# Longer unrolled lead-in for the expert-block software pipeline, and an extra completion wait in the sequential recurrence fallback

A Trainium2 kernel in raw Bass, reviewed for correctness before it was run.

## The reference

~~~python
import numpy as np
import jax
import jax.numpy as jnp
def _softmax(x, axis=-1):
    return jax.nn.softmax(x, axis=axis)
def _gelu(x):
    return jax.nn.gelu(x, approximate=True)
def _silu(x):
    return jax.nn.silu(x)
def _sigmoid(x):
    return jax.nn.sigmoid(x)
def _layernorm(x, axis=-1, eps=1e-05):
    m = jnp.mean(x, axis=axis, keepdims=True)
    v = jnp.var(x, axis=axis, keepdims=True)
    return (x - m) / jnp.sqrt(v + eps)
def _scatter_add(tgt, idx, src, axis=0):
    return tgt.at[idx].add(src)
def _segment_sum(src, seg, n):
    return jax.ops.segment_sum(src, seg, n)
kernel_name = 'mk_lm_tower_d1_tok_ids512_r4_99c064'
def setup_inputs(seed: int=0):
    np.random.seed(seed)
    _w = jnp.asarray
    def _rec_inputs():
        import jax
        import jax.numpy as jnp
        _rk = jax.random.key(seed)
        x = jax.random.randint(jax.random.fold_in(_rk, 1), (4, 512), 0, 12564, jnp.int32)
        return x
    x = _rec_inputs()
    def _L0_tok_setup():
        import jax, jax.numpy as jnp
        import numpy as np
        VOCAB = 50257
        PROJ_DIM = 128
        B, S = (8, 1024)
        key = jax.random.key(seed)
        kx, kw = jax.random.split(key)
        x = jax.random.randint(kx, (B, S), 0, VOCAB)
        W = jax.random.normal(kw, (PROJ_DIM, VOCAB), dtype=jnp.float32) * 0.02
        return {'x': x, 'W': W}
    _L0_tok_all = _L0_tok_setup()
    _L0_tok_in = {k: v for k, v in _L0_tok_all.items() if k in ('W',)}
    del _L0_tok_all
    def _L0_attn_setup():
        import jax, jax.numpy as jnp
        import numpy as np
        BATCH, SEQ, DIN, H, DOUT = (8, 512, 128, 128, 128)
        def _ssm(x, A, B, C):
            xb = jnp.einsum('btd,hd->bth', x, B)
            s0 = jnp.zeros((x.shape[0], A.shape[0]), dtype=x.dtype)
            def step(s, xb_t):
                s = jnp.tanh(s @ A.T + xb_t)
                return (s, s)
            _, states = jax.lax.scan(step, s0, jnp.swapaxes(xb, 0, 1))
            states = jnp.swapaxes(states, 0, 1)
            return jnp.einsum('bth,oh->bto', states, C)
        key = jax.random.key(seed)
        ks = jax.random.split(key, 8)
        s = 1.0 / np.sqrt(H)
        return {'x': jax.random.normal(ks[0], (BATCH, SEQ, DIN), dtype=jnp.float32), 'A': jax.random.normal(ks[1], (H, H), dtype=jnp.float32) * s, 'B': jax.random.normal(ks[2], (H, DIN), dtype=jnp.float32) * s, 'C': jax.random.normal(ks[3], (H, H), dtype=jnp.float32) * s, 'Wg': jax.random.normal(ks[4], (H, H), dtype=jnp.float32) * s, 'bg': jnp.zeros((H,), dtype=jnp.float32), 'Wo': jax.random.normal(ks[5], (DOUT, H), dtype=jnp.float32) * s, 'bo': jnp.zeros((DOUT,), dtype=jnp.float32)}
    _L0_attn_all = _L0_attn_setup()
    _L0_attn_in = {k: v for k, v in _L0_attn_all.items() if k in ('A', 'B', 'C', 'Wg', 'bg', 'Wo', 'bo')}
    del _L0_attn_all
    def _L0_ffn_setup():
        import jax, jax.numpy as jnp
        import numpy as np
        E = 8
        K = 1
        D = 128
        I = 512
        B, T = (2, 512)
        key = jax.random.key(seed)
        ks = jax.random.split(key, 7)
        s = 0.02
        x = jax.random.normal(ks[0], (B, T, D), jnp.float32)
        gate_w = jax.random.normal(ks[1], (E, D), jnp.float32) * s
        w1 = jax.random.normal(ks[2], (E, I, D), jnp.float32) * s
        w2 = jax.random.normal(ks[3], (E, D, I), jnp.float32) * s
        w3 = jax.random.normal(ks[4], (E, I, D), jnp.float32) * s
        sw1 = jax.random.normal(ks[5], (I, D), jnp.float32) * s
        sw2 = jax.random.normal(ks[6], (D, I), jnp.float32) * s
        return {'x': x, 'gate_w': gate_w, 'w1': w1, 'w2': w2, 'w3': w3, 'sw1': sw1, 'sw2': sw2}
    _L0_ffn_all = _L0_ffn_setup()
    _L0_ffn_in = {k: v for k, v in _L0_ffn_all.items() if k in ('gate_w', 'w1', 'w2', 'w3', 'sw1', 'sw2')}
    del _L0_ffn_all
    return {'x': x, 'L0_tok_W': _L0_tok_in['W'], 'L0_attn_A': _L0_attn_in['A'], 'L0_attn_B': _L0_attn_in['B'], 'L0_attn_C': _L0_attn_in['C'], 'L0_attn_Wg': _L0_attn_in['Wg'], 'L0_attn_bg': _L0_attn_in['bg'], 'L0_attn_Wo': _L0_attn_in['Wo'], 'L0_attn_bo': _L0_attn_in['bo'], 'L0_ffn_gate_w': _L0_ffn_in['gate_w'], 'L0_ffn_w1': _L0_ffn_in['w1'], 'L0_ffn_w2': _L0_ffn_in['w2'], 'L0_ffn_w3': _L0_ffn_in['w3'], 'L0_ffn_sw1': _L0_ffn_in['sw1'], 'L0_ffn_sw2': _L0_ffn_in['sw2']}
def reference(x, L0_tok_W, L0_attn_A, L0_attn_B, L0_attn_C, L0_attn_Wg, L0_attn_bg, L0_attn_Wo, L0_attn_bo, L0_ffn_gate_w, L0_ffn_w1, L0_ffn_w2, L0_ffn_w3, L0_ffn_sw1, L0_ffn_sw2):
    import jax
    import jax.numpy as jnp
    def _L0_tok_ref(x, W):
        import jax, jax.numpy as jnp
        import numpy as np
        VOCAB = 50257
        PROJ_DIM = 128
        B, S = (8, 1024)
        return jnp.take(W.T, x, axis=0)
    def _L0_attn_ref(x, A, B, C, Wg, bg, Wo, bo):
        import jax, jax.numpy as jnp
        import numpy as np
        BATCH, SEQ, DIN, H, DOUT = (8, 512, 128, 128, 128)
        def _ssm(x, A, B, C):
            xb = jnp.einsum('btd,hd->bth', x, B)
            s0 = jnp.zeros((x.shape[0], A.shape[0]), dtype=x.dtype)
            def step(s, xb_t):
                s = jnp.tanh(s @ A.T + xb_t)
                return (s, s)
            _, states = jax.lax.scan(step, s0, jnp.swapaxes(xb, 0, 1))
            states = jnp.swapaxes(states, 0, 1)
            return jnp.einsum('bth,oh->bto', states, C)
        h = _ssm(x, A, B, C)
        gated = jax.nn.sigmoid(jnp.einsum('bth,gh->btg', h, Wg) + bg) * h
        return jnp.einsum('bth,oh->bto', gated, Wo) + bo
    def _L0_ffn_ref(x, gate_w, w1, w2, w3, sw1, sw2):
        import jax, jax.numpy as jnp
        import numpy as np
        E = 8
        K = 1
        D = 128
        I = 512
        B, T = (2, 512)
        xf = x.reshape(-1, D)
        logits = xf @ gate_w.T
        wts, idx = jax.lax.top_k(logits, K)
        wts = jax.nn.softmax(wts, axis=-1)
        comb = jnp.einsum('nke,nk->ne', jax.nn.one_hot(idx, E, dtype=xf.dtype), wts)
        h = jax.nn.silu(jnp.einsum('nd,eid->nei', xf, w1)) * jnp.einsum('nd,eid->nei', xf, w3)
        y = jnp.einsum('nei,edi->nd', h * comb[:, :, None], w2)
        y = y + jax.nn.gelu(xf @ sw1.T, approximate=False) @ sw2.T
        return y.reshape(x.shape)
    h = _L0_tok_ref(x, L0_tok_W)
    h = h + _L0_attn_ref(_layernorm(h, axis=-1), L0_attn_A, L0_attn_B, L0_attn_C, L0_attn_Wg, L0_attn_bg, L0_attn_Wo, L0_attn_bo)
    h = h + _L0_ffn_ref(_layernorm(h, axis=-1), L0_ffn_gate_w, L0_ffn_w1, L0_ffn_w2, L0_ffn_w3, L0_ffn_sw1, L0_ffn_sw2)
    return h
_drawn_inputs = setup_inputs
def setup_inputs(seed=0):
    import zlib
    import numpy as np
    out = dict(_drawn_inputs(seed))
    spreads = {'L0_attn_bg': (0.0, 0.1), 'L0_attn_bo': (0.0, 0.1)}
    factors = {}
    for name, (base, spread) in spreads.items():
        noise = np.random.default_rng([zlib.crc32(name.encode()), seed]).standard_normal(out[name].shape)
        drawn = base * np.exp(spread * noise) if base else spread * noise
        out[name] = jnp.asarray(drawn.astype(out[name].dtype))
    for name, factor in factors.items():
        out[name] = (out[name] * factor).astype(out[name].dtype)
    return out
~~~

## The kernel before

This version passed the check below.

~~~python
from contextlib import ExitStack
import numpy as np
import concourse.bass as bass
from concourse import mybir
P = 128
BATCH, SEQ = 4, 512
EXPERTS, INNER = 8, 512
CHUNK = 32
CHUNKS = SEQ // CHUNK
WARM = 48
COLS = CHUNKS * BATCH
PADC = 2 * BATCH
XW = COLS + PADC
STEPS = WARM + CHUNK
MAIN = (1 + WARM) * COLS
TILES = BATCH * SEQ // P
GROUPS = TILES // 4
GC = 4 * P
IC = INNER // P
BLOCKS = TILES + EXPERTS - 1
ROW = P + 2
NO_ROW = 4096
EPS = 1e-5
TOL = 2.0 ** -18
F32 = mybir.dt.float32
I32 = mybir.dt.int32
ALU = mybir.AluOpType
ACT = mybir.ActivationFunctionType
AX = mybir.AxisListType
C_IDENT, C_RANK, C_ONES, C_REV, C_CARRY, C_BLOCK, C_EPS, C_POW = 0, 128, 256, 384, 512, 640, 824, 840
C_END = 856
def shape_constants():
    c = np.zeros((P, C_END), np.float32)
    j = np.arange(P)
    c[:, C_IDENT:C_IDENT + P] = np.eye(P)
    c[:, C_RANK:C_RANK + P] = -(j[:, None] >= j[None, :]).astype(np.float32)
    c[:, C_ONES:C_ONES + P] = 1.0
    c[:, C_REV:C_REV + P] = np.tile(EXPERTS - np.arange(EXPERTS), TILES)
    c[:, C_CARRY:C_CARRY + P] = np.tile(np.arange(TILES) > 0, EXPERTS)
    c[:, C_BLOCK:C_BLOCK + BLOCKS * EXPERTS] = np.repeat(np.arange(BLOCKS), EXPERTS)
    c[:, C_EPS:C_EPS + TILES] = EPS
    c[:, C_POW:C_POW + TILES] = -0.5
    return c
def row_ids():
    q, t = np.arange(P)[:, None], np.arange(TILES)[None, :]
    pos = (q // BATCH % CHUNKS) * CHUNK + 2 * t + q // COLS
    return np.stack([(q % BATCH) * SEQ + pos, t * P + q], -1).astype(np.int32)
def build(nc, tok, ids, consts, emb, sq, bg, bo, gate, w1, w3, w2, sw1, sw2, out, dispatch, resid):
    with ExitStack() as ctx:
        def sb(name, shape, dt=F32):
            return ctx.enter_context(nc.sbuf_tensor(name, shape, dt))
        def sem(name):
            return ctx.enter_context(nc.semaphore(name))
        bank = [ctx.enter_context(nc.psum_tensor(f"bank{i}", [P, 512], F32)) for i in range(8)]
        tok_sb = sb("tok_sb", [P, TILES], I32)
        cst = sb("cst", [P, C_END])
        sq_sb = sb("sq_sb", [P, 5, P])
        bg_sb = sb("bg_sb", [P, 1])
        half_bg = sb("half_bg", [P, 1])
        bo_sb = sb("bo_sb", [P, P])
        gate_sb = sb("gate_sb", [P, EXPERTS])
        w1_sb = sb("w1_sb", [P, EXPERTS * INNER])
        w3_sb = sb("w3_sb", [P, EXPERTS * INNER])
        w2_sb = sb("w2_sb", [P, EXPERTS * INNER])
        sw1_sb = sb("sw1_sb", [P, INNER])
        sw2_sb = sb("sw2_sb", [P, IC, P])
        ident = cst[:, C_IDENT:C_IDENT + P]
        ones = cst[:, C_ONES:C_ONES + P]
        at, bt, ct, wgt, wot = (sq_sb[:, i, :] for i in range(5))
        emb_rows = sb("emb_rows", [P, TILES, P])
        stats = sb("stats", [P, TILES, 6])
        meanvar = sb("meanvar", [P, TILES, 2])
        vareps = sb("vareps", [P, TILES])
        rstd = sb("rstd", [P, TILES])
        norm_rows = sb("norm_rows", [P, TILES, P])
        x_in = sb("x_in", [P, CHUNK * XW])
        states = sb("states", [P, (1 + STEPS) * COLS])
        piece = sb("piece", [P, CHUNK, BATCH])
        diff = sb("diff", [P, COLS - BATCH])
        diff2 = sb("diff2", [P, COLS - BATCH])
        close = sb("close", [P, COLS - BATCH])
        close_row = sb("close_row", [P, 1])
        agree = sb("agree", [1, 1])
        agree_i = sb("agree_i", [1, 1], I32)
        resid_bo = sb("resid_bo", [P, TILES, P])
        hid = sb("hid", [P, 2, GC])
        gate_t = sb("gate_t", [P, 2, GC])
        gated = sb("gated", [P, 2, GC])
        attn_out = sb("attn_out", [P, TILES, P])
        stats2 = sb("stats2", [P, TILES, 6])
        meanvar2 = sb("meanvar2", [P, TILES, 2])
        vareps2 = sb("vareps2", [P, TILES])
        rstd2 = sb("rstd2", [P, TILES])
        rows = sb("rows", [P, TILES, ROW])
        x_ffn = sb("x_ffn", [P, TILES * P])
        ET = EXPERTS * TILES
        top = sb("top", [P, TILES])
        is_top = sb("is_top", [P, ET])
        rev_top = sb("rev_top", [P, ET])
        first_rev = sb("first_rev", [P, TILES])
        onehot = sb("onehot", [P, ET])
        upto = sb("upto", [P, ET])
        place = sb("place", [P, ET])
        place_all = sb("place_all", [P, ET])
        place_own = sb("place_own", [P, ET])
        blocks_i0 = sb("blocks_i0", [P, EXPERTS], I32)
        blocks_i = sb("blocks_i", [P, EXPERTS], I32)
        blocks_end = sb("blocks_end", [P, EXPERTS])
        blocks_start = sb("blocks_start", [P, EXPERTS])
        slot_f = sb("slot_f", [P, TILES])
        slot_i = sb("slot_i", [P, TILES], I32)
        past = sb("past", [1, BLOCKS * EXPERTS])
        block_expert_f = sb("block_expert_f", [1, BLOCKS])
        block_expert = sb("block_expert", [1, BLOCKS], I32)
        fill = sb("fill", [P, ROW])
        ids_all = sb("ids_all", [P, BLOCKS, 2])
        act_sh = sb("act_sh", [P, 2, IC, GC])
        base = sb("base", [P, TILES, P])
        xblk = sb("xblk", [P, 2, P])
        xblk_t = sb("xblk_t", [P, 2, P])
        silu = sb("silu", [P, 2, INNER])
        prod = sb("prod", [P, 2, INNER])
        prod_t = sb("prod_t", [P, 2, INNER])
        idb = [sb(f"idb{i}", [P, 2], I32) for i in range(2)]
        res_blk = [sb(f"res_blk{i}", [P, P]) for i in range(2)]
        out_blk = [sb(f"out_blk{i}", [P, P]) for i in range(2)]
        tok_in, small_in, weights_in = sem("tok_in"), sem("small_in"), sem("weights_in")
        sh_weights_in = sem("sh_weights_in")
        ids_in, filled, fill_stored = sem("ids_in"), sem("filled"), sem("fill_stored")
        gathered = [sem(f"gathered{g}") for g in range(GROUPS)]
        dve_step, pool_step = sem("dve_step"), sem("pool_step")
        var_ready, rstd_ready, norm_ready = sem("var_ready"), sem("rstd_ready"), sem("norm_ready")
        norm_turned, x_ready, pads_zero = sem("norm_turned"), sem("x_ready"), sem("pads_zero")
        pre_ready, state_ready = sem("pre_ready"), sem("state_ready")
        close_ready, close_turned, agree_ready = sem("close_ready"), sem("close_turned"), sem("agree_ready")
        seq_pre, seq_state, seq_kept = sem("seq_pre"), sem("seq_state"), sem("seq_kept")
        bg_ready, resid_ready = sem("bg_ready"), sem("resid_ready")
        c_done, hid_ready, wg_done, tanh_ready, gated_ready, wo_done, attn_ready = (
            sem(n) for n in ("c_done", "hid_ready", "wg_done", "tanh_ready", "gated_ready", "wo_done", "attn_ready"))
        var2_ready, rstd2_ready, rows_ready, rows_turned, xffn_ready, logits_done = (
            sem(n) for n in ("var2_ready", "rstd2_ready", "rows_ready", "rows_turned", "xffn_ready", "logits_done"))
        onehot_ready, counts_done, slots_ready, experts_ready = (
            sem(n) for n in ("onehot_ready", "counts_done", "slots_ready", "experts_ready"))
        dispatched = sem("dispatched")
        up_done, gelu_done, down_done, base_ready, base_stored = (
            sem(n) for n in ("up_done", "gelu_done", "down_done", "base_ready", "base_stored"))
        all_ids_in = sem("all_ids_in")
        xblk_in = [sem(f"xblk_in{i}") for i in range(2)]
        res_in = [sem(f"res_in{i}") for i in range(2)]
        out_stored = [sem(f"out_stored{i}") for i in range(2)]
        id_copied, blk_turned, xt_ready, h_done, silu_ready, prod_ready, prod_turned, prodt_ready, y_done, outb_ready = (
            sem(n) for n in ("id_copied", "blk_turned", "xt_ready", "h_done", "silu_ready", "prod_ready",
                             "prod_turned", "prodt_ready", "y_done", "outb_ready"))
        res_zero, first_id_copied = sem("res_zero"), sem("first_id_copied")
        block = ctx.enter_context(nc.Block())
        def pipelined(eng, body, lag):
            lo = lag if lag % 2 == 0 else lag + 1
            hi = lo + (BLOCKS - lo) // 2 * 2
            for k in range(lo):
                body(k, k % 2, k)
            with eng.Fori(0, (hi - lo) // 2) as m:
                for u in range(2):
                    body(m * 2 + (lo + u), u, None)
            for k in range(hi, BLOCKS + lag):
                body(k, k % 2, k)
        def pair_count(k, u, unit):
            return (k - u) * (unit // 2) + unit
        @block.sync
        def _(sp):
            sp.dma_start(tok_sb[:], tok).then_inc(tok_in, 16)
            sp.dma_start(cst[:], consts).then_inc(small_in, 16)
            sp.dma_start(sq_sb[:], sq).then_inc(small_in, 16)
            sp.dma_start(bg_sb[:], bg).then_inc(small_in, 16)
            sp.dma_start(bo_sb[:], bo.to_broadcast([P, P])).then_inc(small_in, 16)
            sp.dma_start(gate_sb[:], gate).then_inc(small_in, 16)
            sp.dma_start(rows[:].bitcast(I32)[:, :, P:ROW], ids).then_inc(ids_in, 16)
            sp.wait_ge(filled, 2)
            sp.dma_start(dispatch.rearrange("(k p) c -> p k c", p=P),
                         fill[:].unsqueeze(1).to_broadcast([P, BLOCKS, ROW])).then_inc(fill_stored, 16)
            sp.dma_start(sw1_sb[:], sw1).then_inc(sh_weights_in, 16)
            sp.dma_start(sw2_sb[:], sw2).then_inc(sh_weights_in, 16)
            sp.dma_start(w1_sb[:], w1).then_inc(weights_in, 16)
            sp.dma_start(w3_sb[:], w3).then_inc(weights_in, 16)
            sp.dma_start(w2_sb[:], w2).then_inc(weights_in, 16)
            sp.wait_ge(dispatched, 16 * TILES)
            sp.dma_start(ids_all[:], dispatch.rearrange("(k p) c -> p k c", p=P)[:, :, P:ROW]).then_inc(all_ids_in, 16)
            def load_block(k, u, static):
                if static is None or static >= 2:
                    sp.wait_ge(blk_turned, k - 1)
                sp.dma_start(xblk[:, u, :], dispatch[bass.ds(k * P, P), 0:P]).then_inc(xblk_in[u], 16)
            for k in range(2):
                load_block(k, k, k)
            for g in range(GROUPS):
                sp.wait_ge(base_ready, g + 1)
                sp.dma_start(resid.rearrange("(t p) d -> p t d", p=P)[:, 4 * g:4 * g + 4, :],
                             base[:, 4 * g:4 * g + 4, :]).then_inc(base_stored, 16)
            with sp.Fori(0, (BLOCKS - 3) // 2) as m:
                for u in range(2):
                    load_block(m * 2 + (2 + u), u, None)
            load_block(BLOCKS - 1, (BLOCKS - 1) % 2, BLOCKS - 1)
            for u in range(2):
                sp.wait_ge(out_stored[u], 16 * len(range(u, BLOCKS, 2)))
        @block.gpsimd
        def _(pool):
            pool.wait_ge(tok_in, 16)
            for t in range(TILES):
                pool.indirect_dma_start(out=emb_rows[:, t, :], out_offset=None, in_=emb,
                                        in_offset=bass.IndirectOffsetOnAxis(ap=tok_sb[:, t:t + 1], axis=0),
                                        ).then_inc(gathered[t // 4], 16)
            pool.memset(fill[:, 0:P], 0.0).then_inc(filled, 1)
            pool.memset(fill[:].bitcast(I32)[:, P:ROW], NO_ROW).then_inc(filled, 1)
            pool.wait_ge(small_in, 80)
            for g in range(GROUPS):
                ts = slice(4 * g, 4 * g + 4)
                pool.wait_ge(var_ready, g + 1)
                pool.tensor_tensor(rstd[:, ts], vareps[:, ts], cst[:, C_POW:C_POW + 4], ALU.pow).then_inc(rstd_ready, 1)
            for g in range(GROUPS):
                ts = slice(4 * g, 4 * g + 4)
                pool.tensor_tensor(resid_bo[:, ts, :], emb_rows[:, ts, :],
                                   bo_sb[:].unsqueeze(1).to_broadcast([P, 4, P]), ALU.add).then_inc(resid_ready, 1)
            for i in range(2):
                pool.memset(res_blk[i][:], 0.0).then_inc(res_zero, 1)
            for g in range(GROUPS):
                ts = slice(4 * g, 4 * g + 4)
                pool.wait_ge(var2_ready, g + 1)
                pool.tensor_tensor(rstd2[:, ts], vareps2[:, ts], cst[:, C_POW:C_POW + 4], ALU.pow).then_inc(rstd2_ready, 1)
            pool.wait_ge(fill_stored, 16)
            pool.wait_ge(ids_in, 16)
            pool.wait_ge(rows_ready, TILES)
            pool.wait_ge(slots_ready, 1)
            for t in range(TILES):
                pool.indirect_dma_start(out=dispatch, out_offset=bass.IndirectOffsetOnAxis(ap=slot_i[:, t:t + 1], axis=0),
                                        in_=rows[:, t, :], in_offset=None).then_inc(dispatched, 16)
            pool.wait_ge(all_ids_in, 16)
            pool.wait_ge(res_zero, 2)
            last_row = pool.to_reg(TILES * P - 1)
            def step(k, u, static):
                if static is None or static < BLOCKS:
                    if static is None or static >= 2:
                        pool.wait_ge(out_stored[u], pair_count(k - 2, u, 16))
                    pool.tensor_copy(idb[u][:], ids_all[:].bitcast(I32).rearrange("p k c -> p (k c)")[:, bass.ds(k * 2, 2)]
                                     ).then_inc(first_id_copied if static == 0 else id_copied, 1)
                    pool.wait_ge(base_stored, 16 * GROUPS)
                    if static == 0:
                        pool.wait_ge(first_id_copied, 1)
                    else:
                        pool.wait_ge(id_copied, k)
                    pool.indirect_dma_start(out=res_blk[u][:], out_offset=None, in_=resid,
                                            in_offset=bass.IndirectOffsetOnAxis(ap=idb[u][:, 1:2], axis=0),
                                            bounds_check=last_row, oob_is_err=False).then_inc(res_in[u], 16)
                if static is None or static >= 1:
                    pool.wait_ge(all_ids_in, 16)
                    pool.wait_ge(outb_ready, k)
                    pool.indirect_dma_start(out=out, out_offset=bass.IndirectOffsetOnAxis(ap=idb[1 - u][:, 0:1], axis=0),
                                            in_=out_blk[1 - u][:], in_offset=None,
                                            bounds_check=last_row, oob_is_err=False).then_inc(out_stored[1 - u], 16)
            pipelined(pool, step, 1)
        @block.tensor
        def _(pe):
            pe.wait_ge(small_in, 80)
            for g in range(GROUPS):
                if g >= 2:
                    pe.wait_ge(x_ready, g - 1)
                for i in range(4):
                    t = 4 * g + i
                    pe.wait_ge(norm_ready, t + 1)
                    mm = pe.transpose(bank[g % 2][:, i * P:(i + 1) * P], norm_rows[:, t, :], ident)
                mm.then_inc(norm_turned, 1)
            pe.wait_ge(x_ready, GROUPS)
            pe.wait_ge(pads_zero, 1)
            for i in range(STEPS):
                shift = -((i - WARM) // CHUNK)
                p = (i - WARM) % CHUNK
                x_at = p * XW + PADC - shift * BATCH
                pre = bank[i % 2][:, 0:COLS]
                pe.matmul(pre, bt, x_in[:, x_at:x_at + COLS], start=True, stop=False)
                pe.wait_ge(state_ready, i + 1)
                pe.matmul(pre, at, states[:, i * COLS:(i + 1) * COLS], start=False, stop=True).then_inc(pre_ready, 1)
            pe.wait_ge(close_ready, 1)
            pe.transpose(bank[2][0:1, 0:P], close_row[:, 0:1], ident).then_inc(close_turned, 1)
            pe.wait_ge(agree_ready, 1)
            ok = pe.value_load(agree_i[0:1, 0:1], min_val=0, max_val=1)
            with pe.If(ok == 0):
                with pe.Fori(0, CHUNKS) as c:
                    for p in range(CHUNK):
                        pre = bank[p % 2][:, 0:BATCH]
                        pe.matmul(pre, bt, x_in[:, bass.ds(c * BATCH + (p * XW + PADC), BATCH)], start=True, stop=False)
                        pe.wait_ge(seq_state, c * CHUNK + (p + 1))
                        pe.matmul(pre, at, piece[:, (p - 1) % CHUNK, :], start=False, stop=True).then_inc(seq_pre, 1)
                pe.wait_ge(seq_kept, CHUNKS)
            pe.wait_ge(state_ready, 1 + STEPS)
            for s in range(GROUPS + 4):
                if s < GROUPS:
                    g = s
                    if g >= 2:
                        pe.wait_ge(hid_ready, g - 1)
                    pe.matmul(bank[g % 2][:], ct, states[:, MAIN + g * GC:MAIN + (g + 1) * GC], start=True, stop=True
                              ).then_inc(c_done, 1)
                if 0 <= s - 1 < GROUPS:
                    g = s - 1
                    pe.wait_ge(hid_ready, g + 1)
                    if g >= 2:
                        pe.wait_ge(tanh_ready, g - 1)
                    pe.matmul(bank[2 + g % 2][:], wgt, hid[:, g % 2, :], start=True, stop=True).then_inc(wg_done, 1)
                if 0 <= s - 2 < GROUPS:
                    g = s - 2
                    pe.wait_ge(gated_ready, g + 1)
                    if g >= 2:
                        pe.wait_ge(attn_ready, g - 1)
                    for i in range(4):
                        mm = pe.matmul(bank[4 + g % 2][:, i * P:(i + 1) * P], gated[:, g % 2, i * P:(i + 1) * P], wot,
                                       start=True, stop=True)
                    mm.then_inc(wo_done, 1)
                if 0 <= s - 4 < GROUPS:
                    g = s - 4
                    if g >= 1:
                        pe.wait_ge(xffn_ready, g)
                    for i in range(4):
                        pe.wait_ge(rows_ready, 4 * g + i + 1)
                        mm = pe.transpose(bank[6][:, i * P:(i + 1) * P], rows[:, 4 * g + i, 0:P], ident)
                    mm.then_inc(rows_turned, 1)
                    pe.wait_ge(xffn_ready, g + 1)
                    for i in range(4):
                        t = 4 * g + i
                        mm = pe.matmul(bank[7][:, t * EXPERTS:(t + 1) * EXPERTS], x_ffn[:, t * P:(t + 1) * P], gate_sb[:],
                                       start=True, stop=True)
                    if g == GROUPS - 1:
                        mm.then_inc(logits_done, 1)
            def up(g):
                for i in range(IC):
                    n = g * IC + i
                    if n >= 2:
                        pe.wait_ge(gelu_done, n - 1)
                    pe.matmul(bank[n % 2][:], sw1_sb[:, i * P:(i + 1) * P], x_ffn[:, g * GC:(g + 1) * GC],
                              start=True, stop=True).then_inc(up_done, 1)
            def down(g):
                pe.wait_ge(gelu_done, (g + 1) * IC)
                if g >= 2:
                    pe.wait_ge(base_ready, g - 1)
                for t in range(4):
                    for i in range(IC):
                        mm = pe.matmul(bank[2 + g % 2][:, t * P:(t + 1) * P], act_sh[:, g % 2, i, t * P:(t + 1) * P],
                                       sw2_sb[:, i, :], start=(i == 0), stop=(i == IC - 1))
                mm.then_inc(down_done, 1)
            pe.wait_ge(sh_weights_in, 32)
            up(0)
            pe.wait_ge(onehot_ready, 1)
            pe.matmul(bank[4][:, 0:P], ones, onehot[:], start=True, stop=True)
            pe.matmul(bank[5][:, 0:P], cst[:, C_RANK:C_RANK + P], onehot[:], start=True, stop=True).then_inc(counts_done, 1)
            up(1)
            down(0)
            up(2)
            down(1)
            up(3)
            down(2)
            down(3)
            pe.wait_ge(weights_in, 48)
            pe.wait_ge(experts_ready, 1)
            pe.wait_ge(base_ready, GROUPS)
            def turn_block(k, u):
                pe.wait_ge(xblk_in[u], pair_count(k, u, 16))
                pe.transpose(bank[5][:, 0:P], xblk[:, u, :], ident).then_inc(blk_turned, 1)
            def step(k, u, static):
                live = lambda d: static is None or 0 <= static - d < BLOCKS
                if live(0):
                    e = pe.value_load(block_expert[0:1, bass.ds(k, 1)], min_val=0, max_val=EXPERTS - 1)
                    pe.wait_ge(xt_ready, k + 1)
                    if static is None or static >= 2:
                        pe.wait_ge(prod_ready, k - 1)
                    pe.matmul(bank[u][:], xblk_t[:, u, :], w1_sb[:, bass.ds(e * INNER, INNER)], start=True, stop=True
                              ).then_inc(h_done, 1)
                    pe.matmul(bank[2 + u][:], xblk_t[:, u, :], w3_sb[:, bass.ds(e * INNER, INNER)], start=True, stop=True
                              ).then_inc(h_done, 1)
                if live(-1):
                    turn_block(k + 1, 1 - u)
                if live(1):
                    pe.wait_ge(prod_ready, k)
                    if static is None or static >= 2:
                        pe.wait_ge(prodt_ready, k - 1)
                    for i in range(IC):
                        mm = pe.transpose(bank[4][:, i * P:(i + 1) * P], prod[:, 1 - u, i * P:(i + 1) * P], ident)
                    mm.then_inc(prod_turned, 1)
                if live(2):
                    e2 = pe.value_load(block_expert[0:1, bass.ds(k - 2, 1)], min_val=0, max_val=EXPERTS - 1)
                    pe.wait_ge(prodt_ready, k - 1)
                    if static is None or static >= 3:
                        pe.wait_ge(outb_ready, k - 2)
                    for i in range(IC):
                        mm = pe.matmul(bank[6][:, 0:P], prod_t[:, u, i * P:(i + 1) * P],
                                       w2_sb[:, bass.ds(e2 * INNER + i * P, P)], start=(i == 0), stop=(i == IC - 1))
                    mm.then_inc(y_done, 1)
            turn_block(0, 0)
            pipelined(pe, step, 2)
        @block.scalar
        def _(act):
            for g in range(GROUPS):
                act.wait_ge(norm_turned, g + 1)
                dst = x_in[:, 8 * g * XW:(8 * g + 8) * XW].rearrange("h (p k) -> h p k", k=XW)[:, :, PADC:XW]
                act.activation(dst, bank[g % 2][:].rearrange("h (p k) -> h p k", k=COLS), ACT.Copy).then_inc(x_ready, 1)
            for i in range(STEPS):
                act.wait_ge(pre_ready, i + 1)
                act.activation(states[:, (i + 1) * COLS:(i + 2) * COLS], bank[i % 2][:, 0:COLS], ACT.Tanh
                               ).then_inc(state_ready, 1)
            act.wait_ge(agree_ready, 1)
            ok = act.value_load(agree_i[0:1, 0:1], min_val=0, max_val=1)
            with act.If(ok == 0):
                with act.Fori(0, CHUNKS) as c:
                    for p in range(CHUNK):
                        act.wait_ge(seq_pre, c * CHUNK + (p + 1))
                        act.activation(piece[:, p, :], bank[p % 2][:, 0:BATCH], ACT.Tanh).then_inc(seq_state, 1)
                    act.wait_ge(seq_state, c * CHUNK + (CHUNK + 1))
                    act.activation(states[:, MAIN:].rearrange("h (p k) -> h p k", k=COLS)[:, :, bass.ds(c * BATCH, BATCH)],
                                   piece[:], ACT.Copy).then_inc(seq_kept, 1)
            act.wait_ge(bg_ready, 1)
            for s in range(GROUPS + 2):
                if s < GROUPS:
                    g = s
                    act.wait_ge(wg_done, g + 1)
                    if g >= 2:
                        act.wait_ge(gated_ready, g - 1)
                    act.activation(gate_t[:, g % 2, :], bank[2 + g % 2][:], ACT.Tanh, bias=half_bg[:, 0:1], scale=0.5
                                   ).then_inc(tanh_ready, 1)
                if s >= 2:
                    g = s - 2
                    act.wait_ge(rows_turned, g + 1)
                    act.activation(x_ffn[:, g * GC:(g + 1) * GC], bank[6][:], ACT.Copy).then_inc(xffn_ready, 1)
            for n in range(GROUPS * IC):
                g, i = divmod(n, IC)
                act.wait_ge(up_done, n + 1)
                if g >= 2:
                    act.wait_ge(down_done, g - 1)
                act.activation(act_sh[:, g % 2, i, :], bank[n % 2][:], ACT.Gelu).then_inc(gelu_done, 1)
            def step(k, u, static):
                if static is None or static < BLOCKS:
                    act.wait_ge(h_done, k * 2 + 1)
                    if static is None or static >= 2:
                        act.wait_ge(prod_ready, k - 1)
                    act.activation(silu[:, u, :], bank[u][:], ACT.Silu).then_inc(silu_ready, 1)
                if static is None or static >= 1:
                    act.wait_ge(prod_turned, k)
                    if static is None or static >= 3:
                        act.wait_ge(y_done, k - 2)
                    act.activation(prod_t[:, 1 - u, :], bank[4][:], ACT.Copy).then_inc(prodt_ready, 1)
            pipelined(act, step, 1)
        @block.vector
        def _(dve):
            n_step = [0]
            def then_wait(ins):
                n_step[0] += 1
                ins.then_inc(dve_step, 1)
                dve.wait_ge(dve_step, n_step[0])
            dve.memset(states[:, 0:COLS], 0.0)
            dve.memset(piece[:, CHUNK - 1, :], 0.0).then_inc(seq_state, 1)
            dve.memset(x_in[:].rearrange("h (p k) -> h p k", k=XW)[:, :, 0:PADC], 0.0).then_inc(pads_zero, 1)
            dve.memset(diff[:], 0.0).then_inc(state_ready, 1)
            dve.wait_ge(small_in, 80)
            dve.tensor_scalar(half_bg[:], bg_sb[:], 0.5, None, ALU.mult).then_inc(bg_ready, 1)
            def statistics(src, st, mv, ve, g, ready):
                for t in range(4 * g, 4 * g + 4):
                    ins = dve.bn_stats(st[:, t, :], src[:, t, :])
                then_wait(ins)
                for t in range(4 * g, 4 * g + 4):
                    ins = dve.bn_aggr(mv[:, t, :], st[:, t, :])
                then_wait(ins)
                ts = slice(4 * g, 4 * g + 4)
                dve.tensor_scalar(ve[:, ts], mv[:, ts, 1], EPS, None, ALU.add).then_inc(ready, 1)
            def normalise(dst, src, mv, rs, g, rs_ready, ready):
                dve.wait_ge(rs_ready, g + 1)
                for t in range(4 * g, 4 * g + 4):
                    dve.tensor_scalar(dst[:, t, 0:P], src[:, t, :], mv[:, t, 0:1], rs[:, t:t + 1],
                                      ALU.subtract, ALU.mult).then_inc(ready, 1)
            for g in range(GROUPS):
                dve.wait_ge(gathered[g], 64)
                statistics(emb_rows, stats, meanvar, vareps, g, var_ready)
            for g in range(GROUPS):
                normalise(norm_rows, emb_rows, meanvar, rstd, g, rstd_ready, norm_ready)
            dve.wait_ge(state_ready, 1 + STEPS)
            then_wait(dve.tensor_tensor(diff[:], states[:, MAIN - COLS + BATCH:MAIN],
                                        states[:, STEPS * COLS:(1 + STEPS) * COLS - BATCH], ALU.subtract))
            then_wait(dve.tensor_tensor(diff2[:], diff[:], diff[:], ALU.mult))
            then_wait(dve.tensor_scalar(close[:], diff2[:], TOL * TOL, None, ALU.is_le))
            dve.tensor_reduce(close_row[:], close[:], AX.X, ALU.min).then_inc(close_ready, 1)
            dve.wait_ge(close_turned, 1)
            then_wait(dve.tensor_reduce(agree[:], bank[2][0:1, 0:P], AX.X, ALU.min))
            dve.tensor_copy(agree_i[:], agree[:]).then_inc(agree_ready, 1)
            for s in range(GROUPS + 3):
                if s < GROUPS:
                    g = s
                    dve.wait_ge(c_done, g + 1)
                    if g >= 2:
                        dve.wait_ge(wg_done, g - 1)
                        dve.wait_ge(gated_ready, g - 1)
                    dve.tensor_copy(hid[:, g % 2, :], bank[g % 2][:]).then_inc(hid_ready, 1)
                if 0 <= s - 1 < GROUPS:
                    g = s - 1
                    dve.wait_ge(tanh_ready, g + 1)
                    dve.wait_ge(hid_ready, g + 1)
                    if g >= 2:
                        dve.wait_ge(wo_done, g - 1)
                    dve.scalar_tensor_tensor(out=gated[:, g % 2, :], in0=gate_t[:, g % 2, :], scalar=1.0,
                                             in1=hid[:, g % 2, :], op0=ALU.add, op1=ALU.mult).then_inc(gated_ready, 1)
                if 0 <= s - 2 < GROUPS:
                    g = s - 2
                    ts = slice(4 * g, 4 * g + 4)
                    dve.wait_ge(wo_done, g + 1)
                    dve.wait_ge(resid_ready, g + 1)
                    dve.scalar_tensor_tensor(out=attn_out[:, ts, :], in0=bank[4 + g % 2][:].rearrange("q (t d) -> q t d", t=4),
                                             scalar=0.5, in1=resid_bo[:, ts, :], op0=ALU.mult, op1=ALU.add
                                             ).then_inc(attn_ready, 1)
                    dve.wait_ge(attn_ready, g + 1)
                    statistics(attn_out, stats2, meanvar2, vareps2, g, var2_ready)
                if 0 <= s - 3 < GROUPS:
                    normalise(rows, attn_out, meanvar2, rstd2, s - 3, rstd2_ready, rows_ready)
            te = lambda ap: ap.rearrange("q (t e) -> q t e", e=EXPERTS)
            et = lambda ap: ap.rearrange("q (e t) -> q t e", e=EXPERTS)
            over = lambda ap: ap.unsqueeze(2).to_broadcast([P, TILES, EXPERTS])
            logits = bank[7][:, 0:ET]
            rev = cst[:, C_REV:C_REV + ET]
            dve.wait_ge(logits_done, 1)
            then_wait(dve.tensor_reduce(top[:], te(logits), AX.X, ALU.max))
            then_wait(dve.tensor_tensor(te(is_top[:]), te(logits), over(top[:]), ALU.is_ge))
            then_wait(dve.tensor_tensor(rev_top[:], is_top[:], rev, ALU.mult))
            then_wait(dve.tensor_reduce(first_rev[:], te(rev_top[:]), AX.X, ALU.max))
            dve.tensor_tensor(et(onehot[:]), te(rev), over(first_rev[:]), ALU.is_equal).then_inc(onehot_ready, 1)
            dve.wait_ge(counts_done, 1)
            dve.wait_ge(onehot_ready, 1)
            then_wait(dve.tensor_tensor_scan(upto[:], cst[:, C_CARRY:C_CARRY + ET], bank[4][:, 0:ET], 0.0,
                                             ALU.mult, ALU.add))
            then_wait(dve.tensor_tensor(place[:], bank[5][:, 0:ET], upto[:], ALU.add))
            counts = upto[:].rearrange("q (e t) -> q e t", e=EXPERTS)[:, :, TILES - 1]
            then_wait(dve.tensor_scalar(blocks_i0[:], counts, float(P - 1), None, ALU.add))
            then_wait(dve.tensor_scalar(blocks_i[:], blocks_i0[:], 7, None, ALU.logical_shift_right))
            then_wait(dve.tensor_tensor_scan(blocks_end[:], cst[:, C_ONES:C_ONES + EXPERTS], blocks_i[:], 0.0,
                                             ALU.mult, ALU.add))
            then_wait(dve.tensor_tensor(blocks_start[:], blocks_end[:], blocks_i[:], ALU.subtract))
            e_t = lambda ap: ap.rearrange("q (e t) -> q e t", e=EXPERTS)
            then_wait(dve.scalar_tensor_tensor(out=e_t(place_all[:]),
                                               in0=blocks_start[:].unsqueeze(2).to_broadcast([P, EXPERTS, TILES]),
                                               scalar=float(P), in1=e_t(place[:]), op0=ALU.mult, op1=ALU.add))
            then_wait(dve.tensor_tensor(place_own[:], place_all[:], onehot[:], ALU.mult))
            then_wait(dve.tensor_reduce(slot_f[:], et(place_own[:]), AX.X, ALU.add))
            dve.tensor_copy(slot_i[:], slot_f[:]).then_inc(slots_ready, 1)
            k_e = lambda ap: ap.rearrange("q (k e) -> q k e", e=EXPERTS)
            then_wait(dve.tensor_tensor(k_e(past[:]), k_e(cst[0:1, C_BLOCK:C_BLOCK + BLOCKS * EXPERTS]),
                                        blocks_end[0:1, :].unsqueeze(1).to_broadcast([1, BLOCKS, EXPERTS]), ALU.is_ge))
            then_wait(dve.tensor_reduce(block_expert_f[:], k_e(past[:]), AX.X, ALU.add))
            dve.tensor_scalar(block_expert[:], block_expert_f[:], float(EXPERTS - 1), None, ALU.min
                              ).then_inc(experts_ready, 1)
            for g in range(GROUPS):
                ts = slice(4 * g, 4 * g + 4)
                dve.wait_ge(down_done, g + 1)
                dve.tensor_tensor(base[:, ts, :], bank[2 + g % 2][:].rearrange("q (t d) -> q t d", t=4),
                                  attn_out[:, ts, :], ALU.add).then_inc(base_ready, 1)
            def take_turned(k, u):
                dve.wait_ge(blk_turned, k + 1)
                dve.tensor_copy(xblk_t[:, u, :], bank[5][:, 0:P]).then_inc(xt_ready, 1)
            def step(k, u, static):
                live = lambda d: static is None or 0 <= static - d < BLOCKS
                if live(-1):
                    take_turned(k + 1, 1 - u)
                if live(0):
                    dve.wait_ge(silu_ready, k + 1)
                    dve.wait_ge(h_done, k * 2 + 2)
                    if static is None or static >= 2:
                        dve.wait_ge(prod_turned, k - 1)
                    dve.tensor_tensor(prod[:, u, :], bank[2 + u][:], silu[:, u, :], ALU.mult).then_inc(prod_ready, 1)
                if live(2):
                    dve.wait_ge(y_done, k - 1)
                    dve.wait_ge(res_in[u], pair_count(k - 2, u, 16))
                    if static is None or static >= 4:
                        dve.wait_ge(out_stored[u], pair_count(k - 4, u, 16))
                    dve.tensor_tensor(out_blk[u][:], bank[6][:, 0:P], res_blk[u][:], ALU.add).then_inc(outb_ready, 1)
            take_turned(0, 0)
            pipelined(dve, step, 2)
_ARGS = ("tok", "ids", "consts", "emb", "sq", "bg", "bo", "gate", "w1", "w3", "w2", "sw1", "sw2")
def kernel(x, L0_tok_W, L0_attn_A, L0_attn_B, L0_attn_C, L0_attn_Wg, L0_attn_bg, L0_attn_Wo, L0_attn_bo,
           L0_ffn_gate_w, L0_ffn_w1, L0_ffn_w2, L0_ffn_w3, L0_ffn_sw1, L0_ffn_sw2):
    import concourse.bacc as bacc
    from concourse.bass_utils import run_bass_kernel_spmd
    row = np.ascontiguousarray
    tok = np.asarray(x).reshape(BATCH, CHUNKS, TILES, 2).transpose(3, 1, 0, 2).reshape(P, TILES)
    arrays = {
        "tok": row(tok),
        "ids": row_ids(),
        "consts": shape_constants(),
        "emb": row(np.asarray(L0_tok_W).T),
        "sq": row(np.stack([np.asarray(w).T for w in (L0_attn_A, L0_attn_B, L0_attn_C, L0_attn_Wg, L0_attn_Wo)], 1)),
        "bg": row(np.asarray(L0_attn_bg).reshape(P, 1)),
        "bo": row(np.asarray(L0_attn_bo).reshape(1, P)),
        "gate": row(np.asarray(L0_ffn_gate_w).T),
        "w1": row(np.asarray(L0_ffn_w1).transpose(2, 0, 1).reshape(P, EXPERTS * INNER)),
        "w3": row(np.asarray(L0_ffn_w3).transpose(2, 0, 1).reshape(P, EXPERTS * INNER)),
        "w2": row(np.asarray(L0_ffn_w2).reshape(EXPERTS, P, IC, P).transpose(3, 0, 2, 1).reshape(P, EXPERTS * INNER)),
        "sw1": row(np.asarray(L0_ffn_sw1).T),
        "sw2": row(np.asarray(L0_ffn_sw2).reshape(P, IC, P).transpose(2, 1, 0)),
    }
    nc = bacc.Bacc("TRN2", target_bir_lowering=False, num_devices=1)
    aps = [nc.dram_tensor(n, arrays[n].shape, mybir.dt.from_np(arrays[n].dtype), kind="ExternalInput").ap()
           for n in _ARGS]
    out = nc.dram_tensor("out", (BATCH * SEQ, P), F32, kind="ExternalOutput").ap()
    dispatch = nc.dram_tensor("dispatch", (BLOCKS * P, ROW), F32).ap()
    resid = nc.dram_tensor("resid", (TILES * P, P), F32).ap()
    build(nc, *aps, out, dispatch, resid)
    got = run_bass_kernel_spmd(nc, [arrays], core_ids=[0])
    return got.results[0]["out"].reshape(BATCH, SEQ, P)
~~~

## The change

The expert-block pipeline now peels four steps instead of two before each engine's hardware loop. Every wait that looks back up to four blocks therefore starts in the loop with a real, positive target. The fallback recurrence also makes ScalarE wait until the chunk's states have been copied out of `piece` before the next chunk overwrites it. The results should not change.

~~~diff
--- before.py
+++ after.py
@@ -153,9 +153,9 @@
                              "prod_turned", "prodt_ready", "y_done", "outb_ready"))
         res_zero, first_id_copied = sem("res_zero"), sem("first_id_copied")
         block = ctx.enter_context(nc.Block())
         def pipelined(eng, body, lag):
-            lo = lag if lag % 2 == 0 else lag + 1
+            lo = 4
             hi = lo + (BLOCKS - lo) // 2 * 2
             for k in range(lo):
                 body(k, k % 2, k)
             with eng.Fori(0, (hi - lo) // 2) as m:
@@ -410,8 +410,9 @@
                         act.activation(piece[:, p, :], bank[p % 2][:, 0:BATCH], ACT.Tanh).then_inc(seq_state, 1)
                     act.wait_ge(seq_state, c * CHUNK + (CHUNK + 1))
                     act.activation(states[:, MAIN:].rearrange("h (p k) -> h p k", k=COLS)[:, :, bass.ds(c * BATCH, BATCH)],
                                    piece[:], ACT.Copy).then_inc(seq_kept, 1)
+                    act.wait_ge(seq_kept, c + 1)
             act.wait_ge(bg_ready, 1)
             for s in range(GROUPS + 2):
                 if s < GROUPS:
                     g = s
~~~

## The check

The check is the build for the chip, then a run in the instruction-level simulator with its race detector on. The run must end, and the outputs must be finite and agree with the reference within bounds. The ways it can end:

A. it passes
B. a data race: two accesses to the same memory (SBUF, PSUM or DRAM) that nothing orders, a PSUM bank conflict among them
C. a semaphore race: a wait that different increments can meet, or an increment or clear that is not ordered with a wait and can change what the wait sees
D. deadlock or hang: instructions wait on each other for ever, whether the build finds the cycle, the simulator stops, or the run times out
E. NaN or inf turns up in an output or on the way
F. wrong values: finite, but they differ from the reference by more than the check allows
G. a read of memory that was never written or still holds another tile's data, or an access out of bounds
H. the build refuses the kernel: no space, an operand or instruction that the hardware rules do not allow, or a check of the builder such as low-precision accumulation
I. the chip stops the program with an error

## The review, before the run

**Trip counts in `pipelined`.** `BLOCKS` is 16 + 8 − 1 = 23.
- Before, both lags gave `lo = 2`, `hi = 22` and ten loop trips.
- Now `lo = 4` and `hi = 4 + 19 // 2 * 2 = 22`, so nine trips cover k = 4..21.
- The tail still runs from 22 to `BLOCKS + lag − 1`, which is 23 for GpSimd and ScalarE and 24 for TensorE and VectorE.
- Every k is executed once. `lo` stays even, so `u` still equals k % 2 in the loop and the `idb`, `res_blk`, `out_blk`, `xblk_t`, `prod` and `prod_t` slots do not swap.
- SyncE's `load_block` loop does not use `pipelined` and is unchanged.

**Waits at k = 2 and 3, now taken with `static` set.** This is the main risk, because a guard could drop a wait that used to be emitted.
- GpSimd: the `static >= 2` guard keeps the wait on `out_stored[u]`. `pair_count(0,0,16)` and `pair_count(1,1,16)` are both 16, the stores of blocks 0 and 1. `id_copied` reaches k because only block 0 uses `first_id_copied`.
- TensorE: the `prod_ready` and `prodt_ready` guards at `static >= 2` stay. `outb_ready` at `static >= 3` is dropped only at k = 2, where the old target was k − 2 = 0. At k = 3 it waits for 1, which protects bank 6.
- ScalarE: `y_done` at `static >= 3` is dropped only at k = 2, where its target was 0. At k = 3 it waits for 1 before `prod_t` slot 0 is reused.
- VectorE: `out_stored` at `static >= 4` is dropped at k = 2 and 3. The old targets were (−2)·8 + 16 = 0 for both. The first reuse of `out_blk[0]` is at k = 4, in the loop, with target 16.

Every dropped wait was already met at zero and ordered nothing. The `live(d)` conditions at 2 and 3 are all true, as they are for `None`, so no piece of work is skipped.

**Input and residual counts.**
- `turn_block(k + 1, 1 - u)` at k = 3 waits for `pair_count(4,0,16) = 48`, which is blocks 0, 2 and 4 on `xblk_in[0]`.
- `res_in[u]` at k = 2 and 3 waits for 16. GpSimd reuses `res_blk[u]` only after the matching `out_stored`, which follows VectorE's read.

**Cross-engine cycles.** The order of instructions on each engine is unchanged. GpSimd's wait for `outb_ready` k still depends on VectorE step k + 1, which needs nothing later from GpSimd. No new cycle arises.

**Build.** The lead-in adds four `value_load` calls on TensorE: two `e` and two `e2`. Each value is consumed within its own step, and the same forms already appear unrolled in the lead-in and tail. Register pressure would matter only if dead values were never released. Slices such as `bass.ds(k * 2, 2)` take plain integers and stay in range.

**Fallback wait.** `act.wait_ge(seq_kept, c + 1)` follows the copy that increments `seq_kept` once per trip. After trip c the count is c + 1, so the wait is reachable and exact.
- ScalarE is the only incrementer. TensorE's final wait for `CHUNKS` = 16 still matches sixteen increments.
- The wait orders the copy's read of `piece` before the next trip writes `piece[:, 0, :]`.
- TensorE does not need ScalarE to pass this wait before the copy completes, so nothing can stall.
- `seq_state` counts are untouched: one memset increment plus 32 per chunk.
- If `agree` is 1 this code is not reached.

**Numerics and memory.** No operand, shape, dtype, PSUM bank or accumulation flag changes. `res_blk` is still zeroed before the bounds-checked gathers, and `fill` still covers unused dispatch rows.

The place that deserves the least trust is the extra unrolled register use on TensorE, followed by the dropped zero-target waits.

Chances: A 93%, B 2%, C 1%, D 1%, E 0.3%, F 0.5%, G 0.4%, H 1.5%, I 0.3%.

Forecast: A

## The result

The version passed the check.

## An earlier try

An earlier version of this change failed with a data race:

~~~text
RaceCondition: Single-core race (core 0)
WRITE(piece) without proper synchronization with prior op READ(piece) which is Activation instruction #117, but this WRITE is only synchronized with Activation instructions through #116.
Prior Instruction I-2033 : ACT Activation out=[dt.float32@states_set:R[Activation_tmp_2031][[5184, 128], [64, 32], [1, 4]]] in=[dt.float32@piece_set:[[128, 128], [1, 128]], 0, 1, 0] func=ActivationFunctionType.Copy  update:S[seq_kept]++1
Current Instruction I-1897 : ACT Activation wait:S[seq_pre]>=R[Activation_tmp_1894] out=[dt.float32@piece_set:[[128, 128], [1, 4]]] in=[dt.float32@bank0_set:[[512, 128], [1, 4]], 0, 1, 0] func=ActivationFunctionType.Tanh  update:S[seq_state]++1
~~~

From that version to this one:

~~~diff
--- before.py
+++ after.py
@@ -21,7 +21,7 @@
 ROW = P + 2
 NO_ROW = 4096
 EPS = 1e-5
-TOL = 0.0
+TOL = 2.0 ** -18
 F32 = mybir.dt.float32
 I32 = mybir.dt.int32
 ALU = mybir.AluOpType
@@ -411,6 +411,7 @@
                     act.wait_ge(seq_state, c * CHUNK + (CHUNK + 1))
                     act.activation(states[:, MAIN:].rearrange("h (p k) -> h p k", k=COLS)[:, :, bass.ds(c * BATCH, BATCH)],
                                    piece[:], ACT.Copy).then_inc(seq_kept, 1)
+                    act.wait_ge(seq_kept, c + 1)
             act.wait_ge(bg_ready, 1)
             for s in range(GROUPS + 2):
                 if s < GROUPS:
~~~

## Which parts matter

Each of these was run through the same check:

- the change without its part at lines 157 to 157 (from `lo = lag if lag % 2 == 0 else lag + 1`) of the kernel before: passed the check
- the change without its part at lines 414 to 414 (from `act.wait_ge(bg_ready, 1)`) of the kernel before: passed the check

## Why

**`piece` in the fallback.** ScalarE's copy reads all of `piece`. The next chunk's first Tanh then writes `piece[:, 0, :]`. The earlier try failed on exactly this pair.

- Its tool text names a Copy that reads the whole of `piece` and updates `seq_kept`. The racing op is a Tanh from bank 0 into the first four columns of `piece`, which is p = 0.
- Counting ScalarE's `activation` calls gives 4 for `x_ready`, 80 for `STEPS`, 32 Tanhs for the first chunk, then the copy: 117. That matches "Activation instruction #117", so the copy is trip c = 0 and the write is trip c = 1.
- The write was "only synchronized with Activation instructions through #116". TensorE at c = 1, p = 0 waits for `seq_state` 33, which is one memset and 32 Tanhs. ScalarE learns of those through `seq_pre`, but nothing in that chain covers the copy.

`act.wait_ge(seq_kept, c + 1)` closes the gap on paper. The copy increments `seq_kept` once per trip, so after trip c the count is c + 1. The last target is 16, the same as TensorE's `pe.wait_ge(seq_kept, CHUNKS)`. A target of `c` would leave each newest copy unordered, and `c + 2` would hang ScalarE, which issues the only increments. Neither was run.

**Why this wait did not decide the result.** The change without the wait passed. That version differs from the failed earlier try only in `TOL`: 2.0 ** -18 against 0.0. The racy code is the same in both. So the failing run must have entered `with act.If(ok == 0):`, and the passing one most probably did not. That the branch is skipped is inferred; no run prints `agree_i`. The wait with the fallback actually taken was not run.

**The peeled steps.** With `lo = 4`, `hi` is 4 + 18 = 22, as before. The loop makes nine trips instead of ten, and the tail is unchanged. Steps 2 and 3 now run with `static` set, so the guards matter:

- VectorE's `if static is None or static >= 4:` drops `out_stored` waits at k = 2 and 3. The old loop targets were (−2 − 0)·8 + 16 = 0 and (−1 − 1)·8 + 16 = 0.
- TensorE's `outb_ready` wait and ScalarE's `y_done` wait are dropped only at k = 2, where k − 2 = 0.
- Guards at `static >= 2` still emit their waits. GpSimd's `pair_count(k - 2, u, 16)` gives 16 for both steps.

Every dropped wait was already true at zero. Slot reuse from k = 4 on is covered in the loop: `out_blk[0]` waits for 16 there. All the `live(d)` conditions are true at steps 2 and 3, as they are for `None`, so no work is lost.

An odd `lo` would have broken this. At `lo = 3` the loop would pass u = 0 for odd k, while the lead-in uses k % 2. Slots would swap and `pair_count(k, u, 16)` would give 40 at k = 3, which is not a multiple of 16. Not run.

**Which part was needed.** Neither, for this check. The change without the `lo` edit also passed. No speed effect of the peeling is shown.

## On a chip

By the code, the fallback runs when any overlapping chunk states differ by more than `TOL`, and those states come from repeated Tanh. The Trainium skill ("ScalarE: Activation LUTs") says the engine evaluates piecewise cubics to a per-function error budget; whether a chip run computes the same `agree_i`, or enters the branch that this pass most probably skipped, is not shown. Nothing shown compares simulator and chip Tanh values.

## The review in hindsight

The forecast was right. The deciding step for the peeled pipeline was working out each wait dropped at k = 2 and 3 and concluding "Every dropped wait was already met at zero and ordered nothing." The guards and `pair_count` bear that out.

On the fallback, the review named the exact pair that the earlier try raced on: "The wait orders the copy's read of `piece` before the next trip writes `piece[:, 0, :]`." It also counted `seq_kept` correctly.

One gap is real. It noted "If `agree` is 1 this code is not reached" but did not ask which way the branch goes under `TOL = 2.0 ** -18`. It also did not say that the kernel before had no wait that ordered this pair. The `seq_state` target of `c * CHUNK + (CHUNK + 1)`, with no wait on `seq_kept` on ScalarE, showed that by reading. Its least-trusted place, register use in the unrolled steps, gave no trouble at the build.

## What to carry to other kernels

When a run-time branch guards a fallback, a pass says little about the fallback unless the run enters it; here the same unordered copy failed at one tolerance and passed at another. In a loop that reuses a buffer, check that every read in a trip is ordered before the next trip's write of the same bytes, even when both are on one engine. When peeling more steps from a software pipeline, keep the slot parity and compute the old target of every wait that a static guard now drops, and account for any that is above zero.
